# Deeper hidden-activation rings and a longer layer-0 down-projection lag in a fused two-layer attention and MoE kernel

A Trainium2 kernel in raw Bass, reviewed for correctness before it was run.

## The reference

~~~python
import numpy as np
import jax
import jax.numpy as jnp
def _softmax(x, axis=-1):
    return jax.nn.softmax(x, axis=axis)
def _gelu(x):
    return jax.nn.gelu(x, approximate=True)
def _silu(x):
    return jax.nn.silu(x)
def _sigmoid(x):
    return jax.nn.sigmoid(x)
def _layernorm(x, axis=-1, eps=1e-05):
    m = jnp.mean(x, axis=axis, keepdims=True)
    v = jnp.var(x, axis=axis, keepdims=True)
    return (x - m) / jnp.sqrt(v + eps)
def _scatter_add(tgt, idx, src, axis=0):
    return tgt.at[idx].add(src)
def _segment_sum(src, seg, n):
    return jax.ops.segment_sum(src, seg, n)
kernel_name = 'mk_xattn_ffn_d2_seqx_r8_e19464'
def setup_inputs(seed: int=0):
    np.random.seed(seed)
    _w = jnp.asarray
    def _rec_inputs():
        import jax
        import jax.numpy as jnp
        _rk = jax.random.key(seed)
        x = 4.136e-05 + 0.9999 * jax.random.normal(jax.random.fold_in(_rk, 1), (2, 512, 128), jnp.float32)
        _lenS = 512 - jax.random.randint(jax.random.fold_in(_rk, 7), (2,), 0, max(1, 512 // 4) + 1, jnp.int32)
        _lenS2 = 32 - jax.random.randint(jax.random.fold_in(_rk, 8), (2,), 0, max(1, 32 // 4) + 1, jnp.int32)
        _ctx_1024P = jax.random.normal(jax.random.fold_in(_rk, 11), (2, 16, 128), jnp.float32)
        _ctx_1024c = jax.random.dirichlet(jax.random.fold_in(_rk, 511), 0.3 * jnp.ones((16,), jnp.float32), (2, 32))
        _ctx_1024t = jnp.einsum('bsk,bkd->bsd', _ctx_1024c, _ctx_1024P)
        _ctx_1024t = _ctx_1024t * jax.lax.rsqrt(jnp.mean(jnp.square(_ctx_1024t)) + 1e-12) * 0.953939
        ctx_1024 = 7.22013e-05 + 1.00017 * (_ctx_1024t + 0.3 * jax.random.normal(jax.random.fold_in(_rk, 611), (2, 32, 128), jnp.float32))
        _validS = jnp.arange(512)[None, :] < _lenS[:, None]
        _validS2 = jnp.arange(32)[None, :] < _lenS2[:, None]
        _causal = jnp.tril(jnp.ones((512, 512), dtype=bool))
        mask_BxS2_bk1 = jnp.broadcast_to(_validS2[:, :], (2, 32))
        mask_BxS2_bk0 = jnp.logical_not(jnp.broadcast_to(_validS2[:, :], (2, 32)))
        return (x, ctx_1024, mask_BxS2_bk1, mask_BxS2_bk0)
    x, ctx_1024, mask_BxS2_bk1, mask_BxS2_bk0 = _rec_inputs()
    def _L0_xattn_setup():
        import jax, jax.numpy as jnp
        import numpy as np
        B, S, T, D, H = (4, 256, 256, 128, 16)
        HD = D // H
        key = jax.random.key(seed)
        ks = jax.random.split(key, 7)
        src = jax.random.normal(ks[0], (B, S, D), dtype=jnp.float32)
        tgt = jax.random.normal(ks[1], (B, T, D), dtype=jnp.float32)
        attention_mask = jax.random.bernoulli(ks[2], 0.9, (B, S))
        scale = 1.0 / np.sqrt(D)
        Wq = jax.random.normal(ks[3], (D, D), dtype=jnp.float32) * scale
        Wk = jax.random.normal(ks[4], (D, D), dtype=jnp.float32) * scale
        Wv = jax.random.normal(ks[5], (D, D), dtype=jnp.float32) * scale
        Wo = jax.random.normal(ks[6], (D, D), dtype=jnp.float32) * scale
        return {'src': src, 'tgt': tgt, 'attention_mask': attention_mask, 'Wq': Wq, 'Wk': Wk, 'Wv': Wv, 'Wo': Wo}
    _L0_xattn_all = _L0_xattn_setup()
    _L0_xattn_in = {k: v for k, v in _L0_xattn_all.items() if k in ('Wq', 'Wk', 'Wv', 'Wo')}
    del _L0_xattn_all
    def _L0_ffn_setup():
        import jax, jax.numpy as jnp
        import numpy as np
        H = 128
        I = 256
        E = 8
        B, S = (2, 128)
        def _swiglu(x, wg, wu, wd):
            return jax.nn.silu(x @ wg) * (x @ wu) @ wd
        key = jax.random.key(seed)
        ks = jax.random.split(key, 8)
        sc_h = 1.0 / np.sqrt(H)
        sc_i = 1.0 / np.sqrt(I)
        return {'hidden_states': jax.random.normal(ks[0], (B, S, H), jnp.float32), 'gate_w': jax.random.normal(ks[1], (H, E), jnp.float32) * sc_h, 'sh_gate': jax.random.normal(ks[2], (H, I), jnp.float32) * sc_h, 'sh_up': jax.random.normal(ks[3], (H, I), jnp.float32) * sc_h, 'sh_down': jax.random.normal(ks[4], (I, H), jnp.float32) * sc_i, 'rt_gate': jax.random.normal(ks[5], (E, H, I), jnp.float32) * sc_h, 'rt_up': jax.random.normal(ks[6], (E, H, I), jnp.float32) * sc_h, 'rt_down': jax.random.normal(ks[7], (E, I, H), jnp.float32) * sc_i}
    _L0_ffn_all = _L0_ffn_setup()
    _L0_ffn_in = {k: v for k, v in _L0_ffn_all.items() if k in ('gate_w', 'sh_gate', 'sh_up', 'sh_down', 'rt_gate', 'rt_up', 'rt_down')}
    del _L0_ffn_all
    def _L1_xattn_setup():
        import jax, jax.numpy as jnp
        import numpy as np
        NUM_HEADS, NUM_KV, HEAD_DIM, WIDTH = (4, 1, 32, 128)
        MASK_FILL = -2.3819763e+38
        def _apply_rope(x, positions, max_wavelength=10000.0):
            d = x.shape[-1]
            freq_exp = 2.0 / d * jnp.arange(d // 2, dtype=jnp.float32)
            timescale = max_wavelength ** freq_exp
            radians = positions[..., None].astype(jnp.float32) / timescale
            radians = radians[..., None, :]
            sin, cos = (jnp.sin(radians), jnp.cos(radians))
            x1, x2 = jnp.split(x, 2, axis=-1)
            out = jnp.concatenate([x1 * cos - x2 * sin, x2 * cos + x1 * sin], axis=-1)
            return out.astype(x.dtype)
        def _rmsnorm(x, scale):
            var = jnp.mean(jnp.square(x.astype(jnp.float32)), axis=-1, keepdims=True)
            normed = x * jax.lax.rsqrt(var + 1e-06)
            return (normed * (1 + scale)).astype(x.dtype)
        key = jax.random.key(seed)
        ks = jax.random.split(key, 7)
        B, T, S = (8, 64, 256)
        return {'x': jax.random.normal(ks[0], (B, T, WIDTH), jnp.float32), 'mem_seq': jax.random.normal(ks[1], (B, S, WIDTH), jnp.float32), 'mem_mask': jax.random.randint(ks[2], (B, S), 0, 2).astype(bool), 'rms_scale': jax.random.normal(ks[3], (WIDTH,), jnp.float32) * 0.02, 'q_w': jax.random.normal(ks[4], (NUM_HEADS, WIDTH, HEAD_DIM), jnp.float32) / np.sqrt(WIDTH), 'kv_w': jax.random.normal(ks[5], (2, NUM_KV, WIDTH, HEAD_DIM), jnp.float32) / np.sqrt(WIDTH), 'out_w': jax.random.normal(ks[6], (NUM_HEADS, HEAD_DIM, WIDTH), jnp.float32) / np.sqrt(NUM_HEADS * HEAD_DIM)}
    _L1_xattn_all = _L1_xattn_setup()
    _L1_xattn_in = {k: v for k, v in _L1_xattn_all.items() if k in ('rms_scale', 'q_w', 'kv_w', 'out_w')}
    del _L1_xattn_all
    def _L1_ffn_setup():
        import jax, jax.numpy as jnp
        import numpy as np
        B, S, D, E, F, TOP_K = (4, 256, 128, 8, 512, 2)
        key = jax.random.key(seed)
        k0, k1, k2, k3 = jax.random.split(key, 4)
        init = lambda k, shape, fan: (jax.random.normal(k, shape, jnp.float32) / np.sqrt(fan)).astype(jnp.float32)
        return {'x': jax.random.normal(k0, (B, S, D), jnp.float32), 'gate_w': init(k1, (D, E), D), 'w1': init(k2, (E, D, F), D), 'b1': jnp.zeros((E, F), jnp.float32), 'w2': init(k3, (E, F, D), F), 'b2': jnp.zeros((E, D), jnp.float32)}
    _L1_ffn_all = _L1_ffn_setup()
    _L1_ffn_in = {k: v for k, v in _L1_ffn_all.items() if k in ('gate_w', 'w1', 'b1', 'w2', 'b2')}
    del _L1_ffn_all
    return {'x': x, 'ctx_1024': ctx_1024, 'mask_BxS2_bk1': mask_BxS2_bk1, 'mask_BxS2_bk0': mask_BxS2_bk0, 'L0_xattn_Wq': _L0_xattn_in['Wq'], 'L0_xattn_Wk': _L0_xattn_in['Wk'], 'L0_xattn_Wv': _L0_xattn_in['Wv'], 'L0_xattn_Wo': _L0_xattn_in['Wo'], 'L0_ffn_gate_w': _L0_ffn_in['gate_w'], 'L0_ffn_sh_gate': _L0_ffn_in['sh_gate'], 'L0_ffn_sh_up': _L0_ffn_in['sh_up'], 'L0_ffn_sh_down': _L0_ffn_in['sh_down'], 'L0_ffn_rt_gate': _L0_ffn_in['rt_gate'], 'L0_ffn_rt_up': _L0_ffn_in['rt_up'], 'L0_ffn_rt_down': _L0_ffn_in['rt_down'], 'L1_xattn_rms_scale': _L1_xattn_in['rms_scale'], 'L1_xattn_q_w': _L1_xattn_in['q_w'], 'L1_xattn_kv_w': _L1_xattn_in['kv_w'], 'L1_xattn_out_w': _L1_xattn_in['out_w'], 'L1_ffn_gate_w': _L1_ffn_in['gate_w'], 'L1_ffn_w1': _L1_ffn_in['w1'], 'L1_ffn_b1': _L1_ffn_in['b1'], 'L1_ffn_w2': _L1_ffn_in['w2'], 'L1_ffn_b2': _L1_ffn_in['b2']}
def reference(x, ctx_1024, mask_BxS2_bk1, mask_BxS2_bk0, L0_xattn_Wq, L0_xattn_Wk, L0_xattn_Wv, L0_xattn_Wo, L0_ffn_gate_w, L0_ffn_sh_gate, L0_ffn_sh_up, L0_ffn_sh_down, L0_ffn_rt_gate, L0_ffn_rt_up, L0_ffn_rt_down, L1_xattn_rms_scale, L1_xattn_q_w, L1_xattn_kv_w, L1_xattn_out_w, L1_ffn_gate_w, L1_ffn_w1, L1_ffn_b1, L1_ffn_w2, L1_ffn_b2):
    import jax
    import jax.numpy as jnp
    def _L0_xattn_ref(src, tgt, attention_mask, Wq, Wk, Wv, Wo):
        import jax, jax.numpy as jnp
        import numpy as np
        B, S, T, D, H = (4, 256, 256, 128, 16)
        HD = D // H
        b, s, d = src.shape
        t = tgt.shape[1]
        q = (tgt @ Wq.T).reshape(b, t, H, HD).transpose(0, 2, 1, 3)
        k = (src @ Wk.T).reshape(b, s, H, HD).transpose(0, 2, 1, 3)
        v = (src @ Wv.T).reshape(b, s, H, HD).transpose(0, 2, 1, 3)
        scores = jnp.einsum('bhtd,bhsd->bhts', q, k) / np.sqrt(HD)
        mask = attention_mask[:, None, None, :]
        scores = jnp.where(mask, scores, -jnp.inf)
        attn = jax.nn.softmax(scores, axis=-1)
        out = jnp.einsum('bhts,bhsd->bhtd', attn, v)
        out = out.transpose(0, 2, 1, 3).reshape(b, t, d)
        return out @ Wo.T
    def _L0_ffn_ref(hidden_states, gate_w, sh_gate, sh_up, sh_down, rt_gate, rt_up, rt_down):
        import jax, jax.numpy as jnp
        import numpy as np
        H = 128
        I = 256
        E = 8
        B, S = (2, 128)
        def _swiglu(x, wg, wu, wd):
            return jax.nn.silu(x @ wg) * (x @ wu) @ wd
        b, s, h = hidden_states.shape
        x = hidden_states.reshape(-1, h)
        logits = x @ gate_w
        top_val = jnp.max(logits, axis=-1, keepdims=True)
        top_id = jnp.argmax(logits, axis=-1)
        score = jax.nn.sigmoid(top_val)
        xs = x * score
        g = jnp.einsum('th,ehi->eti', xs, rt_gate)
        u = jnp.einsum('th,ehi->eti', xs, rt_up)
        act = jax.nn.silu(g) * u
        y = jnp.einsum('eti,eih->eth', act, rt_down)
        onehot = jax.nn.one_hot(top_id, E, dtype=x.dtype)
        routed = jnp.einsum('eth,te->th', y, onehot)
        shared = _swiglu(x, sh_gate, sh_up, sh_down)
        return (shared + routed).reshape(b, s, h)
    def _L1_xattn_ref(x, mem_seq, mem_mask, rms_scale, q_w, kv_w, out_w):
        import jax, jax.numpy as jnp
        import numpy as np
        NUM_HEADS, NUM_KV, HEAD_DIM, WIDTH = (4, 1, 32, 128)
        MASK_FILL = -2.3819763e+38
        def _apply_rope(x, positions, max_wavelength=10000.0):
            d = x.shape[-1]
            freq_exp = 2.0 / d * jnp.arange(d // 2, dtype=jnp.float32)
            timescale = max_wavelength ** freq_exp
            radians = positions[..., None].astype(jnp.float32) / timescale
            radians = radians[..., None, :]
            sin, cos = (jnp.sin(radians), jnp.cos(radians))
            x1, x2 = jnp.split(x, 2, axis=-1)
            out = jnp.concatenate([x1 * cos - x2 * sin, x2 * cos + x1 * sin], axis=-1)
            return out.astype(x.dtype)
        def _rmsnorm(x, scale):
            var = jnp.mean(jnp.square(x.astype(jnp.float32)), axis=-1, keepdims=True)
            normed = x * jax.lax.rsqrt(var + 1e-06)
            return (normed * (1 + scale)).astype(x.dtype)
        B, S, _ = mem_seq.shape
        T = x.shape[1]
        G = NUM_HEADS // NUM_KV
        xn = _rmsnorm(x, rms_scale)
        mn = _rmsnorm(mem_seq, rms_scale)
        q = jnp.einsum('BTD,NDH->BTNH', xn, q_w)
        kv = jnp.einsum('BSD,cKDH->cBSKH', mn, kv_w)
        k, v = (kv[0], kv[1])
        q_pos = jnp.broadcast_to(jnp.arange(S, T + S), (B, T))
        k_pos = jnp.broadcast_to(jnp.arange(S), (B, S))
        q = _apply_rope(q, q_pos) * HEAD_DIM ** (-0.5)
        k = _apply_rope(k, k_pos)
        q = q.reshape(B, T, NUM_KV, G, HEAD_DIM)
        logits = jnp.einsum('BTKGH,BSKH->BKGTS', q, k, preferred_element_type=jnp.float32)
        masked = jnp.where(mem_mask[:, None, None, None, :], logits, MASK_FILL)
        probs = jax.nn.softmax(masked, axis=-1).astype(x.dtype)
        enc = jnp.einsum('BKGTS,BSKH->BTKGH', probs, v).reshape(B, T, NUM_HEADS, HEAD_DIM)
        return jnp.einsum('BTNH,NHD->BTD', enc, out_w)
    def _L1_ffn_ref(x, gate_w, w1, b1, w2, b2):
        import jax, jax.numpy as jnp
        import numpy as np
        B, S, D, E, F, TOP_K = (4, 256, 128, 8, 512, 2)
        b, s, d = x.shape
        e = gate_w.shape[1]
        xf = x.reshape(-1, d)
        t = xf.shape[0]
        logits = xf @ gate_w
        top_w, top_idx = jax.lax.top_k(logits, TOP_K)
        top_w = jax.nn.softmax(top_w.astype(jnp.float32), axis=-1).astype(x.dtype)
        combine = jnp.zeros((t, e), x.dtype).at[jnp.arange(t)[:, None], top_idx].add(top_w)
        h = jax.nn.gelu(jnp.einsum('td,edf->tef', xf, w1) + b1, approximate=False)
        y = jnp.einsum('tef,efd->ted', h, w2) + b2
        out = jnp.einsum('ted,te->td', y, combine)
        return out.reshape(b, s, d)
    x = x + _L0_xattn_ref(ctx_1024, _layernorm(x, axis=-1), mask_BxS2_bk1, L0_xattn_Wq, L0_xattn_Wk, L0_xattn_Wv, L0_xattn_Wo)
    x = x + _L0_ffn_ref(_layernorm(x, axis=-1), L0_ffn_gate_w, L0_ffn_sh_gate, L0_ffn_sh_up, L0_ffn_sh_down, L0_ffn_rt_gate, L0_ffn_rt_up, L0_ffn_rt_down)
    x = x + _L1_xattn_ref(_layernorm(x, axis=-1), ctx_1024, mask_BxS2_bk0, L1_xattn_rms_scale, L1_xattn_q_w, L1_xattn_kv_w, L1_xattn_out_w)
    x = x + _L1_ffn_ref(_layernorm(x, axis=-1), L1_ffn_gate_w, L1_ffn_w1, L1_ffn_b1, L1_ffn_w2, L1_ffn_b2)
    return x
_drawn_inputs = setup_inputs
def setup_inputs(seed=0):
    import zlib
    import numpy as np
    out = dict(_drawn_inputs(seed))
    spreads = {'L1_ffn_b1': (0.0, 0.1), 'L1_ffn_b2': (0.0, 0.1)}
    factors = {}
    for name, (base, spread) in spreads.items():
        noise = np.random.default_rng([zlib.crc32(name.encode()), seed]).standard_normal(out[name].shape)
        drawn = base * np.exp(spread * noise) if base else spread * noise
        out[name] = jnp.asarray(drawn.astype(out[name].dtype))
    for name, factor in factors.items():
        out[name] = (out[name] * factor).astype(out[name].dtype)
    return out
~~~

## The kernel before

This version passed the check below.

Parts that the change does not touch are left out, as marked.

~~~python
from contextlib import ExitStack
import numpy as np
import concourse.bass as bass
from concourse import mybir
ALU = mybir.AluOpType
ACT = mybir.ActivationFunctionType
F32 = mybir.dt.float32
F32R = mybir.dt.float32r
BF16 = mybir.dt.bfloat16
U8 = mybir.dt.uint8
U32 = mybir.dt.uint32
AX_X = mybir.AxisListType.X
P = 128
B, S, D = 2, 512, 128
T = S // P
SC = 32
H0, H1 = 16, 4
HD0, HD1 = D // H0, D // H1
E = 8
I0 = 256
C0 = I0 // P
F1 = 512
C1 = F1 // P
U0 = E + 1
W0C = 2 * I0 + C0 * D
W1C = F1 + C1 * D
RAW = 3
LAG0, LAG1 = 3, 3
EARLY = 5
HB, HR = 4, 4
N0, N1 = U0 * C0, E * C1
LN_EPS, RMS_EPS = 1e-5, 1e-6
MASKED0, MASKED1 = 3.0e38, 2.3819763e38
ATT0 = dict(stats=0, normed=1, turned=3, sub01=4, sub23=6, exp=7, sums=8, pt01=10, pt23=11, add=13, normed2=14,
            turned2=16, route=17)
ATT0_PE = dict(normed=2, scores01=3, scores23=5, probs01=9, probs23=10, out=12, normed2=15, logits=16)
ATT1 = [dict(y=2, add_y=4, normed=5, turned=7, rotate=8, softmax=10, exp=10, sums=11, pt=13, add=14, normed2=15,
             turned2=17, route=18, ct=21, b2c=22),
        dict(y=3, add_y=6, normed=8, turned=11, rotate=13, softmax=16, exp=17, sums=18, pt=21, add=24, normed2=26,
             turned2=29, route=32, ct=35, b2c=37)]
ATT1_PE = [dict(y=3, normed=6, queries=7, scores=9, probs=12, out=13, normed2=16, logits=17, weights=20, bias=21),
           dict(y=5, normed=10, queries=12, scores=15, probs=20, out=23, normed2=28, logits=30, weights=34, bias=36)]
PA_ = dict(ctxT=0, wkT=64, wvT=192, bm0s=320, bm0=336, wq=352, ident=480, woT=608, _end=736)
PA_KEYS = PA_["wq"]
PB_ = dict(qw=0, kw=128, vw=160, ow=192, rms=320, gate0=321, gate1=329, b1=337, bm1=369, bm1s=373,
           cosk=377, sink=409, iota=441, _end=449)
def two_moe_layers(nc, x, pack_a, pack_b, selectors, b2_rows, rope_q, ctx, masks, w0, w1, out):
    with ExitStack() as stack:
        def sb(name, shape, dt=F32):
            return stack.enter_context(nc.sbuf_tensor(name, shape, dt))
        def sem(name):
            return stack.enter_context(nc.semaphore(name))
        bank = [stack.enter_context(nc.psum_tensor(f"bank{i}", [P, 512], F32)) for i in range(8)]
        def tiles(ap):
            return ap.rearrange("p (t d) -> p t d", t=T)
        X = sb("X", [P, B, T, D])
        pa = sb("pa", [P, PA_["_end"]])
        pb = sb("pb", [P, PB_["_end"]])
        b2 = sb("b2", [2 * E, D])
        rope = sb("rope", [P, 2, S])
        ctx_sb = sb("ctx_sb", [B * SC, D])
        mask_u8 = sb("mask_u8", [1, 2, B * SC], U8)
        maskb = sb("maskb", [1, 2, B * SC], BF16)
        ones1 = sb("ones1", [1, P], BF16)
        neg_half = sb("neg_half", [P, T])
        KVbd = sb("KVbd", [P, 2, B, H0, SC])
        Kbd, Vbd = KVbd[:, 0], KVbd[:, 1]
        M0 = sb("M0", [P, B, 512])
        VW0 = sb("VW0", [P, B, 4, D])
        zT = sb("zT", [P, S])
        Sc = sb("Sc", [P, T, H0, SC])
        PT = KVbd[:].rearrange("p k b h s -> p (k b h s)").rearrange("p (t c q) -> p t c q", t=T, c=4)
        mx0 = sb("mx0", [P, T, H0])
        sm0 = sb("sm0", [P, T, H0])
        rs0 = sb("rs0", [P, T, H0])
        csq = sb("csq", [B * SC, D])
        cms = sb("cms", [B * SC, 1])
        cve = sb("cve", [B * SC, 1])
        crs = sb("crs", [B * SC, 1])
        mn = sb("mn", [B * SC, D])
        mnT = sb("mnT", [P, B * SC])
        rms1 = sb("rms1", [P, 1])
        wq1 = sb("wq1", [P, H1, HD1])
        wq1s = sb("wq1s", [P, H1, HD1])
        wk1 = sb("wk1", [P, H1, HD1])
        wk1s = sb("wk1s", [P, H1, HD1])
        wv1 = sb("wv1", [P, H1, HD1])
        kr = sb("kr", [P, 3, B, SC])
        Kbd1 = sb("Kbd1", [P, B, H1, SC])
        Vbd1 = sb("Vbd1", [P, B, H1, SC])
        VW1 = sb("VW1", [P, B, D])
        qr = sb("qr", [P, 2, S])
        S1 = sb("S1", [P, T * H1, SC])
        P1T = sb("P1T", [P, T, P])
        mx1 = sb("mx1", [P, T * H1])
        sm1 = sb("sm1", [P, T * H1])
        rs1 = sb("rs1", [P, T * H1])
        st = sb("st", [P, T, 6])
        mv = sb("mv", [P, T, 2])
        ve = sb("ve", [P, T])
        rstd = sb("rstd", [P, T])
        ZA = sb("ZA", [P, T, D])
        ZF = sb("ZF", [P, B, T, D])
        gates = sb("gates", [P, 2, 2, E], F32R)
        zhi = sb("zhi", [P, B, S], F32R)
        zlo = sb("zlo", [P, B, S], F32R)
        lg = sb("lg", [P, T, E])
        top = sb("top", [P, T, 8])
        ix = sb("ix", [P, T, 8], U32)
        ixf = sb("ixf", [P, T, 2])
        th = sb("th", [P, T])
        df = sb("df", [P, T])
        sc = sb("sc", [P, T, 2])
        oh = sb("oh", [P, T, E])
        oh2 = sb("oh2", [P, T, E])
        ohs = sb("ohs", [P, B, T, E])
        cmb = sb("cmb", [P, T, E])
        c16 = sb("c16", [P, T, 2 * E], F32R)
        cT16 = sb("cT16", [2 * E, B, S], F32R)
        selr = sb("selr", [2 * E, E, P], F32R)
        b2hi = sb("b2hi", [2 * E, D], F32R)
        b2lo = sb("b2lo", [2 * E, D], F32R)
        b2c = sb("b2c", [P, S])
        raw = sb("raw", [P, RAW, W1C])
        whi = sb("whi", [P, E * W1C], F32R)
        wlo = sb("wlo", [P, E * W1C], F32R)
        w0hi, w0lo = (w[:, 0:U0 * W0C].rearrange("p (u c) -> p u c", u=U0) for w in (whi, wlo))
        w1hi, w1lo = (w[:].rearrange("p (e c) -> p e c", e=E) for w in (whi, wlo))
        xm = sb("xm", [P, 2, T, D])
        xmhi = sb("xmhi", [P, 2, S], F32R)
        xmlo = sb("xmlo", [P, 2, S], F32R)
        sg = sb("sg", [P, 2, S])
        h = sb("h", [P, HB, S])
        hhi = sb("hhi", [P, HR, S], F32R)
        hlo = sb("hlo", [P, HR, S], F32R)
        yT = sb("yT", [P, S])
        cbs = sg
        ym = xm[:].rearrange("p k t d -> p k (t d)")
        sel = ym[0:2 * E].rearrange("p a b -> p (a b)")
        acc = sb("acc", [P, S])
        ident = pa[:, PA_["ident"]:PA_["ident"] + P]
        def a_(name, n):
            return pa[:, PA_[name]:PA_[name] + n]
        def b_(name, n):
            return pb[:, PB_[name]:PB_[name] + n]
        def over_rows(ap, n):
            return ap.unsqueeze(1).to_broadcast([ap.shape[0], n, ap.shape[1]])
        def over_cols(ap, n):
            return ap.unsqueeze(2).to_broadcast([ap.shape[0], ap.shape[1], n])
        names = """keys_in pa_in pb_in sel_in b2_in rope_in ctx_in mask_in out_stored
            const_set maskb_set kv0_psum kbd0_set m0_psum m0_set vbd0_set vw0_psum vw0_set
            csq_set cve_set crs_set mn_set mnT_psum mnT_set rms1_set wts1_set kv1_psum kr_parts kr_set kvbd1_set
            vw1_psum vw1_set sel_set b2hi_set b2lo_set
            stats_set aggr_set ve_set rstd_set za_set zf_set x_updated
            zaT_psum zaT_set s_psum mx0_set s_sub s_exp sm0_set rs0_set pT_psum pT_set o_psum
            zfT_psum zhi_set zlo_set gates_hi_set gates_set lg_psum lg_set top_set ix_set ixf_set oh_set th_set sc_set ohs_set
            yT_set yT_psum q_psum q_sin q_set l1_psum mx1_set s1_sub s1_exp sm1_set rs1_set p1_norm p1T_psum
            p1T_set o1_psum df_set sc1_set oh2_set ohw_set cmb_set c16hi_set c16_set cT_psum cT_set b2_psum b2c_set
            w0hi_set w1hi_set w_lo_set xm_set xmT_psum xmhi_set xmlo_set gu_psum silu_set h_set hhi_set hlo_set
            down0_done up_psum gelu_hi_set gelu_set hi1_set lo1_set down1_done cb_psum cbs_set ym_set acc_set
            accT_psum last_psum""".split()
        s = {n: sem(n) for n in names}
        x_in = [sem(f"x_in{g}") for g in range(B)]
        p_norm = [sem(f"p_norm{t}") for t in range(T)]
        w_in = [sem(f"w_in{i}") for i in range(RAW)]
        X_ORDER = [("a", 0), ("a", 1), ("f", 0), ("b", 0), ("f", 1), ("b", 1), ("o", 0), ("o", 1)]
        LN_ORDER = [("a", 0), ("A", 0), ("a", 1), ("A", 1), ("b", 0), ("B", 0), ("b", 1), ("B", 1)]
        def x_count(stage, g):
            return T * (X_ORDER.index((stage, g)) + 1)
        def ln_count(stage, g):
            return LN_ORDER.index((stage, g)) + 1
        def scores_bank(g, t):
            return bank[6 + t % 2 if g else 4 + t]
        def out_tile(g, t):
            return (bank[6] if g else bank[t])[:, t * D:(t + 1) * D]
        def last_bank(t):
            return bank[(6, 7, 5, 1)[t]]
        def r_count(layer, g):
            return layer * B + g + 1
        def gu_after(n):
            return 2 * C0 * ((n // E) * U0 + n % E + 2)
        def w1_free(e):
            units = min(U0, -(-(e + 1) * W1C // W0C))
            return N0 + units * C0
        W1_AT0 = {w1_free(e) - N0 + LAG0 + 1: e for e in range(E) if w1_free(e) - N0 + LAG0 + 1 < N0}
        W1_AT1 = {3 + 2 * k: e for k, e in enumerate(sorted(set(range(E)) - set(W1_AT0.values())))}
        def turns_masked(g, u, c):
            return u + 1 < U0 and c == 0
        def tick(*sides):
            for side in sides:
                next(side, None)
        x_d = x.rearrange("b (p t) d -> b p (t d)", t=T)
        out_d = out.rearrange("b (p t) d -> b p (t d)", t=T)
        block = stack.enter_context(nc.Block())
        @block.sync
        def _(sp):
            sp.dma_start(X[:, 0].rearrange("p t d -> p (t d)"), x_d[0]).then_inc(x_in[0], 16)
            sp.dma_start(pa[:, PA_KEYS:], pack_a[:, PA_KEYS:]).then_inc(s["pa_in"], 16)
            sp.wait_ge(s["pa_in"], 16)
            for w in range(U0 + E):
                if w == 2:
                    sp.dma_start(X[:, 1].rearrange("p t d -> p (t d)"), x_d[1]).then_inc(x_in[1], 16)
                if w >= RAW:
                    sp.wait_ge(s["w_lo_set"], w - RAW + 1)
                if w < U0:
                    sp.dma_start(raw[:, w % RAW, 0:W0C], w0[w]).then_inc(w_in[w % RAW], 16)
                else:
                    sp.dma_start(raw[:, w % RAW, :], w1[w - U0]).then_inc(w_in[w % RAW], 16)
            for g in range(B):
                parts = 1 if g == 0 else 2
                for k in range(parts):
                    n = T // parts
                    sp.wait_ge(s["x_updated"], x_count("o", g) - T + (k + 1) * n)
                    sp.dma_start(out_d[g][:, k * n * D:(k + 1) * n * D],
                                 X[:, g, k * n:(k + 1) * n].rearrange("p t d -> p (t d)")).then_inc(s["out_stored"], 16)
            sp.wait_ge(s["out_stored"], 16 * 3)
        @block.gpsimd
        def _(pool):
            nc.gpsimd.memset(neg_half[:], -0.5)
            nc.gpsimd.memset(ones1[:], 1.0).then_inc(s["const_set"], 1)
            pool.wait_ge(s["const_set"], 1)
            def power(stage, g):
                pool.wait_ge(s["ve_set"], ln_count(stage, g))
                nc.gpsimd.tensor_tensor(rstd[:], ve[:], neg_half[:], ALU.pow).then_inc(s["rstd_set"], 1)
            def context_power():
                pool.wait_ge(s["cve_set"], 1)
                nc.gpsimd.tensor_tensor(crs[:], cve[:], neg_half[0:B * SC, 0:1], ALU.pow).then_inc(s["crs_set"], 1)
            def weights_low(w):
                r = w % RAW
                if w < U0:
# ... lines 231 to 315 left out
        def _(act):
# ... lines 317 to 414 left out
            def hidden_high(i):
                act.wait_ge(s["h_set"], i + 1)
                if i >= HR:
                    act.wait_ge(s["down0_done"], i - HR + 1)
                copy(hhi[:, i % HR], h[:, i % HB]).then_inc(s["hhi_set"], 1)
            def weights1_high(e):
                w = U0 + e
# ... lines 422 to 468 left out
            for g in range(B):
                for e in range(E):
                    for c in range(C1):
                        j = g * N1 + e * C1 + c
                        tick(*beside[1 + g:])
                        act.wait_ge(s["up_psum"], j + 1)
                        if j >= HB:
                            act.wait_ge(s["lo1_set"], j - HB + 1)
                        else:
                            act.wait_ge(s["hlo_set"], B * N0 - HB + j + 1)
                        bias = pb[:, PB_["b1"] + e * C1 + c:PB_["b1"] + e * C1 + c + 1]
                        nc.scalar.activation(h[:, j % HB], bank[j % 3][:], ACT.Gelu, bias=bias).then_inc(s["gelu_set"], 1)
                        if j % 2:
                            if j >= HR:
                                act.wait_ge(s["down1_done"], j - HR + 1)
                            else:
                                act.wait_ge(s["down0_done"], B * N0 - HR + j + 1)
                            nc.scalar.activation(hhi[:, j % HR], bank[j % 3][:], ACT.Gelu,
                                                 bias=bias).then_inc(s["gelu_hi_set"], 1)
                        if c == 0 and g * E + e:
# ... lines 489 to 493 left out
        def _(dve):
# ... lines 495 to 751 left out
            def hidden_low(i):
                dve.wait_ge(s["hhi_set"], i + 1)
                if i >= HR:
                    dve.wait_ge(s["down0_done"], i - HR + 1)
                v.tensor_tensor(hlo[:, i % HR], h[:, i % HB], hhi[:, i % HR].bitcast(F32),
                                ALU.subtract).then_inc(s["hlo_set"], 1)
            for _ in attention0(0):
# ... lines 759 to 763 left out
            for g in range(B):
                for u in range(U0):
                    for c in range(C0):
# ... lines 767 to 769 left out
                        dve.wait_ge(s["gu_psum"], 2 * i + 2)
                        if i >= HB:
                            dve.wait_ge(s["hhi_set"], i - HB + 1)
                            dve.wait_ge(s["hlo_set"], i - HB + 1)
                        v.tensor_tensor(h[:, i % HB], sg[:, i % 2], bank[2 * (i % 2) + 1][:],
                                        ALU.mult).then_inc(s["h_set"], 1)
                        if turns_masked(g, u, c):
# ... lines 777 to 786 left out
            for g in range(B):
                for e in range(E):
                    for c in range(C1):
                        j = g * N1 + e * C1 + c
                        tick(*beside[1 + g:])
                        dve.wait_ge(s["gelu_set"], j + 1)
                        if j >= HR:
                            dve.wait_ge(s["down1_done"], j - HR + 1)
                        else:
                            dve.wait_ge(s["down0_done"], B * N0 - HR + j + 1)
                        if j % 2:
                            dve.wait_ge(s["gelu_hi_set"], j // 2 + 1)
                        else:
                            v.tensor_copy(hhi[:, j % HR], h[:, j % HB]).then_inc(s["hi1_set"], 1)
                            dve.wait_ge(s["hi1_set"], j // 2 + 1)
                        v.tensor_tensor(hlo[:, j % HR], h[:, j % HB], hhi[:, j % HR].bitcast(F32),
                                        ALU.subtract).then_inc(s["lo1_set"], 1)
                        if c == LAG1 and g * E + e:
                            weigh_y(g * E + e - 1)
                        if g == 1 and e == 2 and c == 2:
# ... lines 807 to 811 left out
        def _(pe):
# ... lines 813 to 1034 left out
            def down0(i):
# ... lines 1036 to 1040 left out
                o = 2 * I0 + c * D
                product(bank[4][:], w0hi[:, u, o:o + D], w0lo[:, u, o:o + D], hhi[:, i % HR], hlo[:, i % HR],
                        r == 0, r == N0 - 1).then_inc(s["down0_done"], 1)
            def down1(j):
# ... lines 1045 to 1052 left out
                e = n % E
                product(bank[3 + n % 2][:], w1hi[:, e, o:o + D], w1lo[:, e, o:o + D], hhi[:, j % HR], hlo[:, j % HR],
                        c == 0, c == C1 - 1).then_inc(s["down1_done"], 1)
            pe.wait_ge(s["const_set"], 1)
# ... lines 1057 to 1062 left out
            for g in range(B):
                for u in range(U0):
                    for c in range(C0):
# ... lines 1066 to 1082 left out
                        if turns_masked(g, u, c):
                            transpose_masked(g * E + u)
                        if i >= LAG0:
                            down0(i - LAG0)
                        if i:
                            tick(beside[g])
            for g in range(B):
                for e in range(E):
                    for c in range(C1):
# ... lines 1092 to 1103 left out
                        product(bank[j % 3][:], w1hi[:, e, c * P:(c + 1) * P], w1lo[:, e, c * P:(c + 1) * P], zhi[:, g],
                                zlo[:, g], True, True).then_inc(s["up_psum"], 1)
                        if j < LAG0:
                            down0(B * N0 - LAG0 + j)
                        if c == 0 and n:
                            spread_weights(n - 1)
                        if j >= LAG1:
                            down1(j - LAG1)
                        if g == 1 and e == 2 and c == 1:
                            transpose_sum()
                        tick(*beside[1 + g:])
            spread_weights(B * E - 1)
            for j in range(B * N1 - LAG1, B * N1):
                down1(j)
            last_sum()
def kernel(**inputs):
# ... lines 1120 to 1146 left out
    pack_b = cols([qw, kvw[0], kvw[1], a["L1_xattn_out_w"].reshape(H1 * HD1, D), a["L1_xattn_rms_scale"][:, None],
                   a["L0_ffn_gate_w"], a["L1_ffn_gate_w"], a["L1_ffn_b1"].reshape(E, C1, P).transpose(2, 0, 1), bm1,
                   bm1 * f32(HD1 ** -0.5), cosk, sink, np.tile(np.arange(E, dtype=f32), (P, 1))], PB_)
# ... lines 1150 to 1162 left out
    for name, v in dict(x=a["x"], pack_a=pack_a, pack_b=pack_b, selectors=selectors, b2_rows=b2_rows, rope_q=rope_q, ctx=ctx, masks=masks,
# ... lines 1164 to 1166 left out
        args.append(nc.dram_tensor(f"in_{name}", v.shape, mybir.dt.from_np(v.dtype), kind="ExternalInput").ap())
    out = nc.dram_tensor("out_0", (B, S, D), F32, kind="ExternalOutput").ap()
# ... lines 1169 to 1172 left out
~~~

## The change

The kernel runs two cross-attention and mixture-of-experts layers with hand-placed semaphores. The hidden activations pass from ScalarE and VectorE to TensorE as high and low float32r parts in the rings `hhi` and `hlo`. This version gives both rings a fifth slot and lets the layer-0 down product trail its gate and up products by four chunks instead of three. TensorE then has one more chunk of slack before it needs a finished hidden part. The fp32 ring `h` stays at four slots.

~~~diff
--- before.py
+++ after.py
@@ -24,11 +24,11 @@
 U0 = E + 1
 W0C = 2 * I0 + C0 * D
 W1C = F1 + C1 * D
 RAW = 3
-LAG0, LAG1 = 3, 3
+LAG0, LAG1 = 4, 3
 EARLY = 5
-HB, HR = 4, 4
+HB, HR = 4, 5
 N0, N1 = U0 * C0, E * C1
 LN_EPS, RMS_EPS = 1e-5, 1e-6
 MASKED0, MASKED1 = 3.0e38, 2.3819763e38
 ATT0 = dict(stats=0, normed=1, turned=3, sub01=4, sub23=6, exp=7, sums=8, pt01=10, pt23=11, add=13, normed2=14,
~~~

## The check

The check is the build for the chip, then a run in the instruction-level simulator with its race detector on. The run must end, and the outputs must be finite and agree with the reference within bounds. The ways it can end:

A. it passes
B. a data race: two accesses to the same memory (SBUF, PSUM or DRAM) that nothing orders, a PSUM bank conflict among them
C. a semaphore race: a wait that different increments can meet, or an increment or clear that is not ordered with a wait and can change what the wait sees
D. deadlock or hang: instructions wait on each other for ever, whether the build finds the cycle, the simulator stops, or the run times out
E. NaN or inf turns up in an output or on the way
F. wrong values: finite, but they differ from the reference by more than the check allows
G. a read of memory that was never written or still holds another tile's data, or an access out of bounds
H. the build refuses the kernel: no space, an operand or instruction that the hardware rules do not allow, or a check of the builder such as low-precision accumulation
I. the chip stops the program with an error

## The review, before the run

**Space.** `hhi` and `hlo` grow by 2 KiB per partition each. Adding up every `sb(...)` gives about 208,228 bytes before and 212,324 after. The Trainium skill (SBUF — State Buffer) leaves about 208 KiB, or 212,992 bytes, after the descriptor scratch. Rounding small tensors up to 32 bytes adds about 220, so it fits with a few hundred bytes to spare. A fifth `h` slot would not fit.

**Layer 0, steady state.** `hidden_high(i)` and `hidden_low(i)` wait for `down0_done >= i - HR + 1`, so `down0(i-5)` is done. That is the previous user of slot `i % 5`. TensorE issues `down0(i-4)` in trip i, so `down0(i-5)` goes out in trip i-1. This is the same distance as before with 3 and 4, and no cycle appears.

**The `h` ring.** HB is 4 and B*N0 = 36 is a multiple of 4. In layer 1 `hlo_set >= B*N0 - HB + j + 1` therefore names the true last user of slot `j % 4`. Safe.

**Lag and schedules.** `W1_AT0` becomes {9:0, 11:1, 13:2, 17:3} and `W1_AT1` is unchanged. Each key moves with the lag, but the lookup lines are not shown.

`down0(17)` now goes out in TensorE's trip 3 of the second group. The `y=2` step waits for it, and the TensorE step `y=3` ticks at the end of that trip. `gu(21)` ahead of it needs only chunk 19, which is already finished. At the end `down0(35)` moves to j=3, before `down1(0)`, and `up(3)` needs only bank 0 free. No hang found.

**The layer 0 to layer 1 handover of `hhi` and `hlo`.** This is the place that deserves the least trust. Layer 1 restarts its slots at `j % HR`, while its guard for `j < HR` is `down0_done >= B*N0 - HR + j + 1`. That guard is right only if chunk 36 - HR + j had used slot `j % HR`, so 36 must be a multiple of HR. It held for 4. With 5, 36 % 5 = 1.

The last layer-0 chunks sit as follows: 31 in slot 1, 32 in 2, 33 in 3, 34 in 4, 35 in 0.

- j=0 writes slot 0, whose last user is chunk 35. It waits for 32, which covers chunks up to 31 only.
- j=1 writes slot 1 (chunk 31) and waits for 33. Safe.
- j=2, 3 and 4 write slots 2, 3 and 4 (chunks 32, 33, 34) and wait for 34, 35 and 36. Safe.

At j=0 VectorE runs `v.tensor_copy(hhi[:, j % HR], h[:, j % HB])` and then the subtraction into `hlo[:, 0]`. It has waited for `gelu_set >= 1` and `down0_done >= 32`. The read is `down0(35)`, using `hhi[:, i % HR]` and `hlo[:, i % HR]` at slot 0. TensorE issues it only at j=3, through `if j < LAG0: down0(B * N0 - LAG0 + j)`.

A fence by another path would have to reach VectorE from `down0(35)`. `gelu_set >= 1` needs only `up(0)`, which precedes all four trailing down products. In the other direction, `up(3)` should need only bank 0 released by the first Gelu, and `down0(35)` needs `hlo_set` at 36. Neither covers VectorE's layer-1 copy. `hi1_set` and `lo1_set` matter to TensorE only from `down1(0)`, which follows.

So a write and a read of slot 0 are unordered, and the write will normally land several products early. The last chunk of group 1 would then be multiplied from layer-1 data, so the values would be wrong too. The race detector should object first. A hidden attention step could order the write before the read, which would leave only wrong values.

**Numerics and shapes.** The arithmetic is untouched, and every ring index shown goes through HR or HB.

Chances: A 3%, B 84%, C 1%, D 2%, E 0%, F 5%, G 1%, H 4%, I 0%.
Forecast: B.

## The result

The version failed with a data race.

~~~text
RaceCondition: Single-core race (core 0)
READ(hhi) without proper synchronization with prior op WRITE(hhi) which is DVE instruction #291, but this READ is only synchronized with DVE instructions through #290.
Prior Instruction I-1677 : DVE TensorCopy wait:S[down0_done]>=32 out=[dt.float32r@hhi_set:[[2560, 128], [1, 512]]] in=[dt.float32@h_set:[[2048, 128], [1, 512]]]  update:S[hi1_set]++1
Current Instruction I-2950 :  PE Matmult wait:S[hlo_set]>=36 out=[dt.float32@bank4_set:[[512, 128], [1, 512]]] in=[dt.float32r@hhi_set:[[2560, 128], [1, 512]], dt.float32r@whi_set+6784:[[8192, 128], [1, 128]]] start_tensor_calc=False stop_tensor_calc=False tile_size=(128, 128) tile_position=(0, 0) 
~~~

## The repair

A later version passed the same check. Against the failing version:

~~~diff
--- before.py
+++ after.py
@@ -19,21 +19,21 @@
 E = 8
 I0 = 256
 C0 = I0 // P
 F1 = 512
 C1 = F1 // P
 U0 = E + 1
 W0C = 2 * I0 + C0 * D
 W1C = F1 + C1 * D
 RAW = 3
-LAG0, LAG1 = 4, 3
+LAG0, LAG1 = 3, 3
 EARLY = 5
-HB, HR = 4, 5
+HB, HR = 3, 4
 N0, N1 = U0 * C0, E * C1
 LN_EPS, RMS_EPS = 1e-5, 1e-6
 MASKED0, MASKED1 = 3.0e38, 2.3819763e38
 ATT0 = dict(stats=0, normed=1, turned=3, sub01=4, sub23=6, exp=7, sums=8, pt01=10, pt23=11, add=13, normed2=14,
             turned2=16, route=17)
 ATT0_PE = dict(normed=2, scores01=3, scores23=5, probs01=9, probs23=10, out=12, normed2=15, logits=16)
 ATT1 = [dict(y=2, add_y=4, normed=5, turned=7, rotate=8, softmax=10, exp=10, sums=11, pt=13, add=14, normed2=15,
              turned2=17, route=18, ct=21, b2c=22),
         dict(y=3, add_y=6, normed=8, turned=11, rotate=13, softmax=16, exp=17, sums=18, pt=21, add=24, normed2=26,
@@ -83,21 +83,22 @@
         wq1 = sb("wq1", [P, H1, HD1])
         wq1s = sb("wq1s", [P, H1, HD1])
         wk1 = sb("wk1", [P, H1, HD1])
         wk1s = sb("wk1s", [P, H1, HD1])
         wv1 = sb("wv1", [P, H1, HD1])
         kr = sb("kr", [P, 3, B, SC])
         Kbd1 = sb("Kbd1", [P, B, H1, SC])
         Vbd1 = sb("Vbd1", [P, B, H1, SC])
         VW1 = sb("VW1", [P, B, D])
-        qr = sb("qr", [P, 2, S])
-        S1 = sb("S1", [P, T * H1, SC])
-        P1T = sb("P1T", [P, T, P])
+        later = Sc[:].rearrange("p t h s -> p (t h s)")
+        qr = later[:, 0:2 * S].rearrange("p (k s) -> p k s", k=2)
+        S1 = later[:, 2 * S:3 * S].rearrange("p (n s) -> p n s", s=SC)
+        P1T = later[:, 3 * S:4 * S].rearrange("p (t q) -> p t q", t=T)
         mx1 = sb("mx1", [P, T * H1])
         sm1 = sb("sm1", [P, T * H1])
         rs1 = sb("rs1", [P, T * H1])
         st = sb("st", [P, T, 6])
         mv = sb("mv", [P, T, 2])
         ve = sb("ve", [P, T])
         rstd = sb("rstd", [P, T])
         ZA = sb("ZA", [P, T, D])
         ZF = sb("ZF", [P, B, T, D])
~~~

## Which parts matter

Each of these was run through the same check:

- only the part of the repair at lines 28 to 30 (from `LAG0, LAG1 = 4, 3`) of the failing version: passed the check
- only the part of the repair at lines 92 to 94 (from `qr = sb("qr", [P, 2, S])`) of the failing version: failed with a data race, as before

## Why

**The fault.** Layer 1 reuses the rings `hhi` and `hlo` but restarts the slot count at `j % HR`. For the first trips its guard is

`dve.wait_ge(s["down0_done"], B * N0 - HR + j + 1)`

which waits for chunk `B * N0 - HR + j` of layer 0. That chunk used slot `j % HR` only if `B * N0` is a multiple of `HR`. `B * N0` is 2 * 9 * 2 = 36, so `HR` = 4 satisfies this by divisibility. With `HR` = 5 it fails, since 36 % 5 is 1.

With five slots, chunks 31 to 35 of layer 0 lie in slots 1, 2, 3, 4 and 0. At j=0 the wait is for 36 - 5 + 0 + 1 = 32, which covers chunks up to 31. The last user of slot 0 is chunk 35. The copy `v.tensor_copy(hhi[:, j % HR], h[:, j % HB])` may therefore overwrite slot 0 before `down0(35)` has read it. For j=1 to 4 the waits are 33 to 36, each enough for the slot's last user.

**How the message fits.** The prior instruction is a DVE `TensorCopy` with `wait:S[down0_done]>=32` and `update:S[hi1_set]++1`, writing `hhi` at slot 0. That is the copy of j=0. Its row length of 2560 is 5 * 512.

The current instruction is a matmul that waits for `S[hlo_set]>=36`, so it belongs to chunk 35. Its weights start at `whi_set+6784`, which is 8 * 768 + 512 + 128, that is u=8 and c=1. Both agree with `down0(35)`.

TensorE issues `down0(35)` at j=3, through `if j < LAG0: down0(B * N0 - LAG0 + j)`. In TensorE's order this follows `up(0)`. In the lines shown, the Gelu of j=0 waits for `up(0)` and for `hlo_set` at 33, and neither needs `down0(35)`. VectorE can therefore pass both of its waits while `down0(35)` is still to come. `hlo_set` reaches 36 before the copy, so the matmul's wait says nothing about it. The tool calls the copy a prior op: in the simulated order the write came first. The subtraction into `hlo[:, j % HR]` sits behind the same wait and has the same gap, though the tool stopped at `hhi`.

**The repair.** The lines with `LAG0, LAG1 = 3, 3` and `HB, HR = 3, 4` alone passed. Within them, `HR` = 4 removes the fault by the arithmetic: at j=0 the wait becomes 33, which covers chunk 32, and 32 is the last chunk in slot 0. This is a cure, because the guard again names the true last reader.

`HB` = 3 is not needed for this. The version before had `HB` = 4 and passed, and 36 is a multiple of 3 as well as of 4, so the same kind of guard on `h` stays right.

No run separates `LAG0` from `HR`. With `LAG0` = 3 and `HR` = 5, `down0(35)` would move to j=2, still after `up(0)`, and the copy would still wait for only 32, so the race should remain (not run). `HR` = 4 with `LAG0` = 4 is also not run.

Moving `qr`, `S1` and `P1T` into `Sc` has nothing to do with the fault. That part alone failed with a data race as before.

**Keeping five slots.** The slot in layer 1 could continue the count, `(B * N0 + j) % HR`, in ScalarE's and VectorE's writes, in VectorE's read of `hhi` for the subtraction, and in `down1`. The existing waits would then name each slot's last user for any `HR` up to 36; space and the lags would still have to be checked. Not run.

The output values of the failing version are not shown, because the detector stopped the run first.

## On a chip

It could do harm on a chip: the engines run in parallel and are ordered only by semaphores (the Trainium skill, "Trainium Architecture — The Big Picture"), and no semaphore shown orders the j=0 copy against `down0(35)`. If the copy lands first, as it did in the simulator, the last chunk of group 1 is multiplied with layer-1 hidden values, giving wrong numbers, and nothing shown here would report it. This rests on the code and that page; no chip run is shown.

## The review in hindsight

The review was right on the letter, the cause and the exact pair of instructions. The step that decided it was: "That guard is right only if chunk 36 - HR + j had used slot `j % HR`, so 36 must be a multiple of HR." It then listed the slots of chunks 31 to 35 and compared each of the five waits with the slot's last user, which left only j=0 open.

It also looked for an indirect fence from `down0(35)` to VectorE and found none in `gelu_set >= 1`, which needs `up(0)` from TensorE. It left out that this Gelu also waits for `hlo_set` at 33, which does not need `down0(35)` either. That separated a real race from a merely loose guard. Its value of 32 for the wait, and its pairing of slot 0 with chunk 35, are what the tool's message shows.

Its check of the `h` ring used the same divisibility test and was sound. Its finding that no hang arises from the longer lag fits the result, since the run got as far as `down0(35)`.

## What to carry to other kernels

When a ring buffer passes from one loop to the next and the second loop restarts its index at zero, a guard of the form total - depth + j + 1 names the slot's last user only if the total is a multiple of the depth. On any change of ring depth, write out the slots of the last chunks of the first loop and compare each early wait of the second loop with the true last reader. Checking the steady state alone does not show this: here no fault was found in that state, and the one gap found was in the first trip after the handover.
